# A change to a kernel

A Trainium2 kernel in Tile. Each change is traced through the code before it is run; then its result is given, and at the end why.

## The reference

~~~python
import numpy as np
import jax
import jax.numpy as jnp
def _softmax(x, axis=-1):
    return jax.nn.softmax(x, axis=axis)
def _gelu(x):
    return jax.nn.gelu(x, approximate=True)
def _silu(x):
    return jax.nn.silu(x)
def _sigmoid(x):
    return jax.nn.sigmoid(x)
def _layernorm(x, axis=-1, eps=1e-05):
    m = jnp.mean(x, axis=axis, keepdims=True)
    v = jnp.var(x, axis=axis, keepdims=True)
    return (x - m) / jnp.sqrt(v + eps)
def _scatter_add(tgt, idx, src, axis=0):
    return tgt.at[idx].add(src)
def _segment_sum(src, seg, n):
    return jax.ops.segment_sum(src, seg, n)
kernel_name = 'mk_macaron_d1_jaxref_r4_2dcbd9'
def setup_inputs(seed: int=0):
    np.random.seed(seed)
    _w = jnp.asarray
    def _L0_attn_setup():
        import jax, jax.numpy as jnp
        import numpy as np
        B, S, E, H, KVH = (2, 256, 512, 16, 4)
        D = E // H
        RATIO = H // KVH
        NEG = -1e+30
        EPS = 1e-08
        LAM_INIT = 0.8 - 0.6 * float(np.exp(-0.3 * 0))
        def _rope(t):
            d2 = t.shape[-1]
            theta = 1.0 / 10000.0 ** (jnp.arange(0, d2, 2, dtype=jnp.float32) / d2)
            ang = jnp.arange(t.shape[1], dtype=jnp.float32)[:, None] * theta[None, :]
            cos = jnp.cos(ang)[None, :, None, :]
            sin = jnp.sin(ang)[None, :, None, :]
            tr = t.reshape(*t.shape[:-1], d2 // 2, 2)
            re, im = (tr[..., 0], tr[..., 1])
            out = jnp.stack([re * cos - im * sin, re * sin + im * cos], axis=-1)
            return out.reshape(t.shape)
        key = jax.random.key(seed)
        ks = jax.random.split(key, 10)
        sc = 0.02
        return {'x': jax.random.normal(ks[0], (B, S, E), jnp.float32), 'Wq': jax.random.normal(ks[1], (E, 2 * H * D), jnp.float32) * sc, 'Wk': jax.random.normal(ks[2], (E, 2 * KVH * D), jnp.float32) * sc, 'Wv': jax.random.normal(ks[3], (E, KVH * D), jnp.float32) * sc, 'Wo': jax.random.normal(ks[4], (E, E), jnp.float32) * sc, 'lq1': jax.random.normal(ks[5], (H, D), jnp.float32) * 0.1, 'lq2': jax.random.normal(ks[6], (H, D), jnp.float32) * 0.1, 'lk1': jax.random.normal(ks[7], (H, D), jnp.float32) * 0.1, 'lk2': jax.random.normal(ks[8], (H, D), jnp.float32) * 0.1, 'rms_w': jnp.ones((D,), jnp.float32)}
    _L0_attn_in = _L0_attn_setup()
    def _L0_ffn_setup():
        import jax, jax.numpy as jnp
        import numpy as np
        NUM_EXPERTS = 16
        C = 1.0
        key = jax.random.key(seed)
        k1, k2, k3 = jax.random.split(key, 3)
        b, s, h = (4, 512, 512)
        return {'x': jax.random.normal(k1, (b, s, h), dtype=jnp.float32), 'router_w': jax.random.normal(k2, (h, NUM_EXPERTS), dtype=jnp.float32) * 0.02, 'router_b': jnp.zeros((NUM_EXPERTS,), dtype=jnp.float32), 'expert_w': jax.random.normal(k3, (h, h), dtype=jnp.float32) * 0.02, 'expert_b': jnp.zeros((h,), dtype=jnp.float32)}
    _L0_ffn_in = _L0_ffn_setup()
    _d = {'L0_attn_x': _L0_attn_in['x'], 'L0_attn_Wq': _L0_attn_in['Wq'], 'L0_attn_Wk': _L0_attn_in['Wk'], 'L0_attn_Wv': _L0_attn_in['Wv'], 'L0_attn_Wo': _L0_attn_in['Wo'], 'L0_attn_lq1': _L0_attn_in['lq1'], 'L0_attn_lq2': _L0_attn_in['lq2'], 'L0_attn_lk1': _L0_attn_in['lk1'], 'L0_attn_lk2': _L0_attn_in['lk2'], 'L0_attn_rms_w': _L0_attn_in['rms_w'], 'L0_ffn_router_w': _L0_ffn_in['router_w'], 'L0_ffn_router_b': _L0_ffn_in['router_b'], 'L0_ffn_expert_w': _L0_ffn_in['expert_w'], 'L0_ffn_expert_b': _L0_ffn_in['expert_b']}
    _x0 = _d['L0_attn_x']
    _d['L0_attn_x'] = jax.random.normal(jax.random.fold_in(jax.random.key(seed), 1), (8, 512, 512), dtype=_x0.dtype)
    del _x0
    return _d
def reference(L0_attn_x, L0_attn_Wq, L0_attn_Wk, L0_attn_Wv, L0_attn_Wo, L0_attn_lq1, L0_attn_lq2, L0_attn_lk1, L0_attn_lk2, L0_attn_rms_w, L0_ffn_router_w, L0_ffn_router_b, L0_ffn_expert_w, L0_ffn_expert_b):
    def _L0_attn_ref(x, Wq, Wk, Wv, Wo, lq1, lq2, lk1, lk2, rms_w):
        import jax, jax.numpy as jnp
        import numpy as np
        B, S, E, H, KVH = (2, 256, 512, 16, 4)
        D = E // H
        RATIO = H // KVH
        NEG = -1e+30
        EPS = 1e-08
        LAM_INIT = 0.8 - 0.6 * float(np.exp(-0.3 * 0))
        def _rope(t):
            d2 = t.shape[-1]
            theta = 1.0 / 10000.0 ** (jnp.arange(0, d2, 2, dtype=jnp.float32) / d2)
            ang = jnp.arange(t.shape[1], dtype=jnp.float32)[:, None] * theta[None, :]
            cos = jnp.cos(ang)[None, :, None, :]
            sin = jnp.sin(ang)[None, :, None, :]
            tr = t.reshape(*t.shape[:-1], d2 // 2, 2)
            re, im = (tr[..., 0], tr[..., 1])
            out = jnp.stack([re * cos - im * sin, re * sin + im * cos], axis=-1)
            return out.reshape(t.shape)
        b, s, _ = x.shape
        q = (x @ Wq).reshape(b, s, H, 2 * D)
        k = (x @ Wk).reshape(b, s, KVH, 2 * D)
        v = (x @ Wv).reshape(b, s, KVH, D)
        q = _rope(q)
        k = _rope(k)
        k = jnp.repeat(k, RATIO, axis=2)
        v = jnp.repeat(v, RATIO, axis=2)
        qd = q.reshape(b, s, H, 2, D)
        kd = k.reshape(b, s, H, 2, D)
        energy = jnp.einsum('bqhad,bkhad->bahqk', qd, kd)
        causal = jnp.triu(jnp.ones((s, s), dtype=bool), 1)
        energy = jnp.where(causal, NEG, energy)
        scores = jax.nn.softmax(energy / np.sqrt(D), axis=-1)
        lam = (jnp.exp(jnp.sum(lq1 * lk1, -1)) - jnp.exp(jnp.sum(lq2 * lk2, -1)) + LAM_INIT)[None, :, None, None]
        diff = scores[:, 0] - lam * scores[:, 1]
        diff = jnp.where(causal, NEG, diff)
        diff = jax.nn.softmax(diff, axis=-1)
        att = jnp.einsum('bhqv,bvhd->bqhd', diff, v)
        att = att * jax.lax.rsqrt(jnp.mean(att * att, axis=-1, keepdims=True) + EPS) * rms_w
        att = att * (1.0 - LAM_INIT)
        return att.reshape(b, s, E) @ Wo
    def _L0_ffn_ref(x, router_w, router_b, expert_w, expert_b):
        import jax, jax.numpy as jnp
        import numpy as np
        NUM_EXPERTS = 16
        C = 1.0
        b, s, h = x.shape
        bs = b * s
        k = min(int(bs * C / NUM_EXPERTS), bs)
        xf = x.reshape(bs, h)
        logits = xf @ router_w + router_b
        S = jax.nn.softmax(logits, axis=-1)
        G, idx = jax.lax.top_k(S.T, k)
        tokens = xf[idx]
        out = jnp.einsum('ekh,hd->ekd', tokens, expert_w) + expert_b
        weighted = G[..., None] * out
        y = jnp.zeros((bs, h), dtype=x.dtype).at[idx.reshape(-1)].add(weighted.reshape(-1, h))
        return y.reshape(b, s, h)
    x = L0_attn_x
    x = x + 0.5 * _L0_ffn_ref(_layernorm(x, axis=-1), L0_ffn_router_w, L0_ffn_router_b, L0_ffn_expert_w, L0_ffn_expert_b)
    x = x + _L0_attn_ref(_layernorm(x, axis=-1), L0_attn_Wq, L0_attn_Wk, L0_attn_Wv, L0_attn_Wo, L0_attn_lq1, L0_attn_lq2, L0_attn_lk1, L0_attn_lk2, L0_attn_rms_w)
    x = x + 0.5 * _L0_ffn_ref(_layernorm(x, axis=-1), L0_ffn_router_w, L0_ffn_router_b, L0_ffn_expert_w, L0_ffn_expert_b)
    return x
_drawn_inputs = setup_inputs
def setup_inputs(seed=0):
    import zlib
    import numpy as np
    out = dict(_drawn_inputs(seed))
    spreads = {'L0_attn_rms_w': (1.0, 0.2), 'L0_ffn_router_b': (0.0, 0.8), 'L0_ffn_expert_b': (0.0, 0.1)}
    factors = {'L0_attn_Wq': 8.0,
     'L0_attn_Wk': 8.0,
     'L0_attn_lq1': 8.0,
     'L0_attn_lq2': 8.0,
     'L0_attn_lk1': 8.0,
     'L0_attn_lk2': 8.0}
    for name, (base, spread) in spreads.items():
        noise = np.random.default_rng([zlib.crc32(name.encode()), seed]).standard_normal(out[name].shape)
        drawn = base * np.exp(spread * noise) if base else spread * noise
        out[name] = jnp.asarray(drawn.astype(out[name].dtype))
    for name, factor in factors.items():
        out[name] = (out[name] * factor).astype(out[name].dtype)
    return out
~~~

## The kernel

This version passes the check below. Parts that the changes do not touch are left out, as marked.

~~~python
from contextlib import ExitStack
from types import SimpleNamespace
import concourse.bass as bass
import concourse.tile as tile
from concourse import mybir
from concourse._compat import with_exitstack
from concourse.masks import make_identity
F32 = mybir.dt.float32
I32 = mybir.dt.int32
AF = mybir.ActivationFunctionType
ALU = mybir.AluOpType
AX = mybir.AxisListType
PSUM = bass.MemoryType.PSUM
P = 128
B, S, E = 8, 512, 512
NT = B * S // P
TPB = S // P
EC = E // P
# ... lines 19 to 21 left out
NEXP = 16
TOPK = B * S // NEXP
# ... lines 24 to 27 left out
C_COSQ, C_SINQ, C_COSK, C_SINK = 0, S, 2 * S, 3 * S
C_SWAP = 4 * S
# ... lines 30 to 32 left out
C_ALL = C_SEG + B
@with_exitstack
def macaron_kernel(
# ... lines 36 to 42 left out
    lq1: bass.AP,
    lq2: bass.AP,
    lk1: bass.AP,
    lk2: bass.AP,
# ... lines 47 to 53 left out
):
    nc = tc.nc
    xt = x.rearrange("b (i p) e -> b p i e", p=P)
    outt = out.rearrange("b (i p) e -> b p i e", p=P)
    keep = ctx.enter_context(tc.tile_pool(name="keep", bufs=1))
    x_sb = [keep.tile([P, TPB, E], F32, name=f"x{b}", tag=f"x{b}") for b in range(B)]
    rb_sb = keep.tile([P, NEXP], F32, name="rb_sb")
    nc.gpsimd.dma_start(rb_sb, router_b.partition_broadcast(P))
    cst = keep.tile([P, 2 * S], F32, name="cst")
    cosk, sink = cst[:, :S], cst[:, S:]
    ident = keep.tile([P, P], F32, name="ident")
    make_identity(nc, ident)
    mpos = keep.tile([P, S], F32, name="mpos")
    nc.gpsimd.memset(mpos, 0.0)
    nc.gpsimd.affine_select(
        out=mpos, in_=mpos, compare_op=ALU.is_ge, fill=BIG, base=2 * (S - Q), pattern=[[-2, S]],
        channel_multiplier=1,
    )
    hsum = keep.tile([P, 32], F32, name="hsum")
    nc.gpsimd.memset(hsum, 1.0 / D)
    for base, mult in ((0, 1), (D - 1, -1)):
        nc.gpsimd.affine_select(
            out=hsum, in_=hsum, compare_op=ALU.is_ge, fill=0.0, base=base,
            pattern=[[-D * mult, 32]], channel_multiplier=mult,
        )
    idle = keep.tile([P, 1], F32, name="idle")
    nc.vector.tensor_reduce(
        idle, ident.rearrange("p (c k) -> p c k", c=4)[:, :, 4:], AX.XY, ALU.add
    )
    parity = keep.tile([P, 2], F32, name="parity")
    of_head = ident.rearrange("p (q h) -> p h q", h=2)
    nc.vector.tensor_reduce(parity, of_head, AX.X, ALU.add)
    root_eps = keep.tile([P, 2], F32, name="root_eps")
    nc.vector.tensor_scalar(root_eps, parity, RMS_EPS**0.5, None, ALU.mult)
    both = keep.tile([P, Q], F32, name="both")
    nc.vector.tensor_tensor(both, of_head[:, 0], of_head[:, 1], ALU.add)
    ln_eps = keep.tile([P, 1], F32, name="ln_eps")
    nc.gpsimd.memset(ln_eps, LN_EPS)
    sum4 = keep.tile([P, NEXP], F32, name="sum4")
    def pool(name, side):
        stack = ExitStack()
        p = stack.enter_context(tc.tile_pool(name=name, bufs=1, side=side, reuse_waits="tile"))
        return SimpleNamespace(tile=p.tile, close=stack.close)
    banks = ctx.enter_context(tc.tile_pool(name="ps", bufs=1, space=PSUM))
    turns = {}
    def bank(of, name, shape=(P, S)):
        n = turns[of] = turns.get(of, -1) + 1
# ... lines 101 to 112 stand in the diff
    wq_sb = wpool.tile([P, EC, 2 * H * D], F32, name="wq_sb")
    wk_sb = wpool.tile([P, EC, 2 * KVH * D], F32, name="wk_sb")
    wv_sb = wpool.tile([P, EC, KVH * D], F32, name="wv_sb")
    wo_sb = keep.tile([P, 2, 2, E], F32, name="wo_sb")
    rms_sb = keep.tile([P, 1], F32, name="rms_sb")
    over = keep.tile([P, 2, 4, 2], F32, name="over")
    nc.gpsimd.memset(over, -1.0)
    neglam = over.rearrange("p g (q a) r -> p (g q) a r", a=2)[:, :, 1, :]
    def load_weights():
        nc.sync.dma_start(cst, consts[:, C_COSK:C_SWAP])
        nc.sync.dma_start(wk_sb, wk.rearrange("(c p) n -> p c n", p=P))
# ... lines 124 to 135 left out
    lsum = [keep.tile([P, H], F32, name=f"lsum{n}", tag=f"lsum{n}") for n in range(2)]
    lqk = {}
    def lambda_load(n, a, c):
        def do(pool):
            lqk[n] = [pool.tile([P, H, D], F32, name=f"l{m}t{n}", tag=f"l{m}t") for m in "qk"]
            nc.sync.dma_start(lqk[n][0], a.partition_broadcast(P))
            nc.sync.dma_start(lqk[n][1], c.partition_broadcast(P))
        return do
    def lambda_products(n):
        return lambda pool: nc.gpsimd.tensor_mul(lqk[n][0], lqk[n][0], lqk[n][1])
    def lambda_sums(n):
        return lambda pool: nc.vector.tensor_reduce(lsum[n], lqk[n][0], AX.X, ALU.add)
    def lambda_exp(n):
        return lambda pool: nc.scalar.activation(lsum[n], lsum[n], AF.Exp)
    def lambda_end(wp):
        nc.gpsimd.tensor_sub(lsum[1], lsum[1], lsum[0])
        nc.gpsimd.tensor_scalar(lsum[1], lsum[1], -LAM_INIT, None, ALU.add)
        for h in range(2):
            nc.gpsimd.tensor_scalar(
                lsum[0].rearrange("p (g h r) -> p g h r", g=KVH, h=2)[:, :, h],
                lsum[1].rearrange("p (g h r) -> p g h r", g=KVH, h=2)[:, :, h],
                parity[:, h : h + 1], None, ALU.mult,
            )
        two = lsum[0].rearrange("p (g h r) -> p g h r", g=KVH, h=2)
        nc.gpsimd.tensor_tensor(neglam, two[:, :, 0], two[:, :, 1], ALU.add)
    def scale_wo_rows(wp):
        nc.gpsimd.tensor_scalar(rms_sb, rms_sb, 1.0 - LAM_INIT, None, ALU.mult)
    def scale_wo(q):
        def do(wp):
            nc.gpsimd.tensor_scalar(
                wo_sb[:, q // 2, q % 2], wo_sb[:, q // 2, q % 2], rms_sb, None, ALU.mult
# ... lines 167 to 191 stand in the diff
            held["eb"] = new("we", "eb", [P, E], tag="eb")
            nc.sync.dma_start(held["eb"], expert_b.partition_broadcast(P))
        def load_choice():
            held["sel"] = new("sel", "sel", [P, C_ALL - C_BLK])
            nc.sync.dma_start(held["sel"], consts[:, C_BLK:])
        def stats_tile(b, i):
            if i == 0:
                mvs[b] = tiny.tile([P, TPB, 2], F32, name=f"mv{f}_{b}", tag="mv")
# ... lines 200 to 214 stand in the diff
            stats_root(b)
            stats_shift(b)
        def normalise(b, tiles=range(TPB), engine=nc.gpsimd):
            first = None
            for i in tiles:
                xns[b, i] = new("xn", f"xn{b}_{i}_", [P, E], bufs=4)
                ins = engine.tensor_scalar(
                    xns[b, i], x_sb[b][:, i, :], rstds[b][:, i : i + 1], nmrs[b][:, i : i + 1],
                    ALU.mult, ALU.add,
                )
                first = first or ins
            return first
        def turn_pe(b, i):
            tps[b, i] = bank(at["tp"], f"tp{f}_{b}_{i}")
            xn = xns.pop((b, i))
            for c in range(EC):
                nc.tensor.transpose(
                    tps[b, i][:, c * P : (c + 1) * P], xn[:, c * P : (c + 1) * P], ident
                )
        def turn_put(b, i):
            if b not in buf:
                buf[b] = new(f"y{b}", f"y{b}_", [P, TPB, E])
            nc.scalar.copy(buf[b][:, i, :], tps.pop((b, i)))
        def turn(b, tiles):
# ... lines 239 to 255 stand in the diff
                nc.tensor.matmul(
                    lgs[b][:, i, :], lgT[b][:, i * P : (i + 1) * P], sum4, start=True, stop=True
                )
        def sums_put(b):
            if "l" not in held:
                held["l"] = new("l", "l", [P, B, TPB, NEXP])
            nc.vector.tensor_tensor(
                held["l"][:, b], lgs.pop(b), rb_sb.unsqueeze(1).to_broadcast([P, TPB, NEXP]),
                ALU.add,
            )
        products = [(b, i, c) for b in range(B) for i in range(TPB) for c in range(EC)]
        def product():
            b, i, c = products.pop(0)
            if c == 0:
                held["yps"] = bank(at["y"], f"yps{f}_{b}_{i}")
            nc.tensor.matmul(
                held["yps"], buf[b][:, i, c * P : (c + 1) * P], held["we"][:, c, :],
                start=(c == 0), stop=(c == EC - 1),
            )
            return (b, i, held["yps"]) if c == EC - 1 else None
        def product_put(b, i, yps):
# ... lines 277 to 297 stand in the diff
            nc.vector.tensor_reduce(m2, l3, AX.X, ALU.add)
# ... lines 299 to 316 stand in the diff
                    expert(1)
            def third():
                logits_pe(b)
                logits_put(b)
# ... lines 321 to 342 stand in the diff
            nc.vector.memset(thr, 0)
            gt = new("xn", "gt", [P, S], bufs=4)
            for bit in range(29, -1, -1):
                cand = tiny.tile([P, 1], I32, name=f"cand{f}_{bit}", tag="cand")
                nc.vector.tensor_scalar(cand, thr, 1 << bit, None, ALU.bitwise_or)
                cnt = tiny.tile([P, 1], F32, name=f"cnt{f}_{bit}", tag="cnt")
                nc.vector.tensor_scalar(
                    gt, st, cand.bitcast(F32), None, ALU.is_ge, ALU.add, accum_out=cnt
                )
                tot = bank(at["tot"], f"tot{f}_{bit}", [P, 1])
                nc.tensor.matmul(tot, blk, cnt, start=True, stop=True)
                expert(per_bit[bit % len(per_bit)])
                ge = tiny.tile([P, 1], I32, name=f"ge{f}_{bit}", tag="ge")
                nc.vector.tensor_scalar(ge, tot, TOPK - 0.5, None, ALU.is_ge)
                nc.vector.scalar_tensor_tensor(
# ... lines 358 to 373 stand in the diff
            nc.vector.scalar_tensor_tensor(gt, st, tf, st, ALU.is_ge, ALU.mult)
            need = tiny.tile([P, 1], F32, name=f"need{f}", tag="need", bufs=1)
            nc.vector.tensor_scalar(need, tot, -1.0, float(TOPK), ALU.mult, ALU.add)
            nc.vector.tensor_scalar(need, need, 0.0, None, ALU.max)
            nc.vector.scalar_tensor_tensor(gt, rank, need, gt, ALU.is_le, ALU.mult)
            cps = bank(at["tot"], f"cps{f}", [P, TPB, B])
            for i in range(TPB):
                nc.tensor.matmul(
                    cps[:, i, :], gt[:, i * P : (i + 1) * P], seg, start=True, stop=True
                )
            held["wt"] = tiny.tile([P, TPB, B], F32, name=f"wt{f}", tag="wt", bufs=1)
# ... lines 385 to 391 stand in the diff
    def attention(f0, f1, home, first_end, projections_end, drain):
        QSCALE = -1.0 / float(D) ** 0.5
        def misc(name):
            return bank(MISC, name)
        def norm_steps(at, b, st):
            mv = tiny.tile([P, TPB, 2], F32, name=f"mv{b}", tag="a_mv", bufs=1)
            rstd = tiny.tile([P, TPB], F32, name=f"rstd{b}", tag="a_rstd", bufs=1)
            nmr = tiny.tile([P, TPB], F32, name=f"nmr{b}", tag="a_nmr", bufs=1)
            hs, ps = {}, {}
            def stats(i):
                s6 = tiny.tile([P, 6], F32, name=f"s6_{b}_{i}", tag="a_s6")
                nc.vector.bn_stats(s6, x_sb[b][:, i, :])
                nc.vector.bn_aggr(mv[:, i, :], s6)
            def scale():
                nc.scalar.activation(rstd, mv[:, :, 1], AF.Ln, bias=ln_eps)
                nc.scalar.activation(rstd, rstd, AF.Exp, scale=-0.5)
            def shift():
                nc.vector.scalar_tensor_tensor(
                    nmr, mv[:, :, 0], -1.0, rstd, ALU.mult, ALU.mult
                )
            def apply(i):
                where, tag = home["h"]
                hs[i] = where.tile([P, E], F32, name=f"h{b}_{i}", tag=tag, bufs=2)
                return nc.gpsimd.tensor_scalar(
                    hs[i], x_sb[b][:, i, :], rstd[:, i : i + 1], nmr[:, i : i + 1],
                    ALU.mult, ALU.add,
                )
            def turn(i):
                ps[i] = misc(f"htp{b}_{i}")
                for c in range(EC):
                    nc.tensor.transpose(
                        ps[i][:, c * P : (c + 1) * P], hs[i][:, c * P : (c + 1) * P], ident
                    )
            def put(i):
                if i == 0:
                    st["hT"] = home["hT"].tile([P, EC, S], F32, name=f"hT{b}", tag="hT")
                nc.scalar.copy(
                    st["hT"][:, :, i * P : (i + 1) * P],
                    ps[i].rearrange("p (c t) -> p c t", c=EC),
                )
            for i in range(TPB):
                at((0, 0, 3, 3)[i], "dve", lambda i=i: stats(i))
                at((6, 6, 8, 9)[i], "pool", lambda i=i: apply(i))
                at((7, 8, 9, 10)[i], "short", lambda i=i: turn(i))
                at((7, 8, 9, 10)[i], "act mid", lambda i=i: put(i))
            at(3, "act", scale)
            at(4, "mid", shift)
        def value_steps(at, o, b, st):
            t = {}
            def pe(h):
                if h == 0:
                    t["ps"] = misc(f"vps{b}")
                for i in (2 * h, 2 * h + 1):
                    for c in range(EC):
                        nc.tensor.matmul(
                            t["ps"][:, i * P : (i + 1) * P],
                            st["hT"][:, c, i * P : (i + 1) * P], wv_sb[:, c, :],
                            start=(c == 0), stop=(c == EC - 1),
                        )
            def act():
                st["v"] = home["v"].tile([P, TPB, KVH * D], F32, name=f"v{b}", tag="v", bufs=2)
                nc.scalar.copy(st["v"].rearrange("p i d -> p (i d)"), t["ps"])
# ... lines 454 to 456 left out
        def rope_steps(at, o, b, gp, n, st):
            name = f"r{b}_{gp}_{n}"
# ... lines 459 to 461 left out
            def pe(h):
                if h == 0:
                    t["ps"] = misc(f"{name}_ps")
                for c in (2 * h, 2 * h + 1):
                    nc.tensor.matmul(
                        t["ps"], w[:, c, c0 : c0 + P], st["hT"][:, c, :],
                        start=(c == 0), stop=(c == EC - 1),
                    )
            def place():
                tiles, tag = st["kq"][gp], f"kq{gp}_"
                if n == 0:
                    tiles["k"] = home[f"kq{gp}"].tile([P, S], F32, name=name, tag=f"{tag}k")
                    return tiles["k"]
                h, r = divmod(n - 1, 2)
                if h == 0:
                    tiles[r] = home[f"kq{gp}"].tile([P, S, 2], F32, name=name, tag=f"{tag}{r}")
                return tiles[r][:, :, h]
            def dve():
                f = 1.0 if n == 0 else QSCALE
                out = t["out"] = place()
                nc.vector.scalar_tensor_tensor(out, t["ps"], f, cosk, ALU.mult, ALU.mult)
                by = home["by"].tile([P, S], F32, name=f"{name}_by", tag="by", bufs=2)
                nc.vector.scalar_tensor_tensor(by, t["ps"], -f, sink, ALU.mult, ALU.mult)
                t["sw"] = home["sw"].tile([P, S], F32, name=f"{name}_sw", tag="sw", bufs=2)
                to = t["sw"].rearrange("(h two) t -> two h t", two=2)
                of = by.rearrange("(h two) t -> two h t", two=2)
# ... lines 488 to 495 left out
        def finish_steps(at, os, b, i, st):
# ... lines 497 to 525 left out
            def turn():
                t["f"] = misc(f"{name}_f")
                for c in range(4):
                    for q in range(4):
                        nc.tensor.matmul(
                            t["f"][q * D : (q + 1) * D, c * P : (c + 1) * P],
                            ident[:, 32 * c + q : 32 * c + q + 1].to_broadcast([P, D]), t["r"],
                            start=True, stop=True, tile_position=(0, q * D),
                        )
# ... lines 535 to 572 left out
        def energies(u, js):
# ... lines 574 to 578 left out
            for j in js:
                for r, part in enumerate(u["parts"]):
                    c = j * nr + r
                    nc.vector.tensor_tensor_reduce(
                        out=u["e"][:, j, part.cols],
                        in0=u["sc"][j][:, part.cols], in1=mpos[:, S - part.n :],
                        scale=1.0, scalar=3e38, op0=ALU.add, op1=ALU.min,
# ... lines 586 to 629 left out
        def difference(u):
# ... lines 631 to 639 left out
            for par in range(2):
                for r, part in enumerate(u["parts"]):
                    s = part.cols
                    u["diff"] = nc.vector.tensor_tensor_reduce(
                        out=u["t"][:, par, r * w : r * w + part.n], in0=u["e"][:, 2 * par, s],
                        in1=u["e"][:, 2 * par + 1, s],
                        scale=u["z"][:, 1, 2 * par * nr + r : 2 * par * nr + r + 1], scalar=3e38,
# ... lines 647 to 659 left out
        def turn_pe(u):
            nr, i = u["nr"], u["i"]
            if u["parts"][0].half == 0:
                u["unit"]["eT"] = home["eT"].tile(
                    [P, 2, i + 1, u["pairs"], 2, P], F32, name=f"eT{u['id']}", tag="eT",
                    bufs=2,
# ... lines 666 to 670 left out
            for par in range(2):
                for c in range(i + 1):
                    for r in range(nr):
                        o = (c * nr + r) * P
                        nc.tensor.transpose(
                            u["tp"][par][:, o : o + P],
                            u["t"][:, par, (r * (i + 1) + c) * P : (r * (i + 1) + c + 1) * P], ident,
                        )
        def turn_copy(u, par):
            nr, i, np = u["nr"], u["i"], u["pairs"]
            o = u["unit"]["eT"][:, par]
            s = u["tp"][par][:, : (i + 1) * nr * P]
# ... lines 683 to 690 left out
            else:
                nc.scalar.copy(o, s)
# ... lines 693 to 719 left out
        def placer(k0):
            return lambda o, slot, fn: slots.setdefault((k0 + o, slot), []).append(fn)
        def fill(k, slot, after=None):
            if slot == "act mid":
                fill(k, "act first")
            for fn in slots.pop((k, slot), ()):
                first = fn()
# ... lines 727 to 738 left out
        for b in range(B):
            for gp in range(2):
                starts.append(len(blocks))
                for i in range(TPB):
                    for pairs in ((0, 1),) if i < 2 else ((0,), (1,)):
                        info = {}
                        for halves in ((0, 1),) if i == 0 else ((0,), (1,)):
                            parts, o = [], 0
                            for half in halves:
                                n = i * P + (half + 1) * Q
                                for pair in pairs:
                                    parts.append(SimpleNamespace(
                                        half=half, pair=pair, n=n, cols=slice(o, o + n)
                                    ))
                                    o += n
                            blocks.append(dict(
                                id=f"{b}_{gp}_{i}_{pairs[0]}_{halves[0]}", b=b, gp=gp, i=i,
# ... lines 756 to 759 left out
        starts.append(K)
        sts = {}
        def plan(ph):
            b, gp = divmod(ph, 2)
            at = placer(starts[ph])
            if gp == 0:
                if b < B:
                    for n, o in enumerate((0, 0, 1, 2, 3)):
                        rope_steps(at, o, b, 1, n, sts[b])
                    if b + 1 < B:
# ... lines 770 to 777 stand in the diff
                        rope_steps(at, o, b + 1, 0, n, sts[b + 1])
                    value_steps(at, 3, b + 1, sts[b + 1])
                finish_steps(at, (4, 5, 5, 7, 9), b, 0, sts[b])
                finish_steps(at, (6, 7, 7, 9, 10), b, 1, sts[b])
                if b == B - 1:
                    for n, os in enumerate(EARLY):
                        early_steps(at, n, *os)
        def early_steps(at, b, o_stats, o_root, o_norm, o_turn, o_logits, o_sums, o_prod):
            done = {}
            for i in range(TPB):
                at(o_stats[i], "dve", lambda i=i: f1.stats_tile(b, i))
                at(o_norm[i], "pool", lambda i=i: f1.normalise(b, (i,)))
                at(o_turn[i], "short", lambda i=i: f1.turn_pe(b, i))
                at(o_turn[i], "act mid", lambda i=i: f1.turn_put(b, i))
                def products(i=i):
                    done[i] = [f1.product() for c in range(EC)][-1]
                at(o_prod[i], "long", products)
                at(o_prod[i] + 1, "act first", lambda i=i: f1.product_put(*done[i]))
                at(o_prod[i] + 1, "pool", lambda i=i: f1.product_bias(b, i))
            at(o_root, "act", lambda: f1.stats_root(b))
            at(o_root + 1, "mid", lambda: f1.stats_shift(b))
            at(o_logits, "short", lambda: f1.logits_pe(b))
            at(o_logits, "act mid", lambda: f1.logits_put(b))
            at(o_sums, "short", lambda: f1.sums_pe(b))
            at(o_sums, "dve", lambda: f1.sums_put(b))
        sts[0] = new_batch()
        order = ("short", "long", "long 2", "act mid", "mid", "dve", "act", "pool")
        pre = placer(-20)
        norm_steps(pre, 0, sts[0])
        for n in range(R + 1):
            rope_steps(pre, 12 + n, 0, 0, n, sts[0])
        updates = [(b, i) for b in range(1, B) for i in range(TPB)]
        def update_some(count):
            for _ in range(min(count, len(updates))):
                f0.update(*updates.pop(0))
        for o, count in PRE_UPDATES.items():
            pre(o, "dve", lambda count=count: update_some(count))
        for o, count in PRE_PRODUCTS.items():
            pre(o, "short", lambda count=count: f0.expert(count))
# ... lines 817 to 819 left out
        assert not updates and not f0.products
        first_end()
        value_steps(placer(-2), 0, 0, sts[0])
# ... lines 823 to 826 left out
        def scores_next(k):
            if k + 1 < K:
                blocks[k + 1]["st"] = sts[blocks[k + 1]["b"]]
                scores(blocks[k + 1])
        for k in range(K + 13):
            u = blocks[k] if k < K else None
            u1, uE, u2, u3 = (blocks[k - d] if 0 <= k - d < K else None for d in (1, 2, 3, 4))
            if k in starts:
                ph = starts.index(k)
                if ph == 2 * B - 1:
                    projections_end()
                plan(ph)
                if ph < 2 * B and ph % 2 == 0:
                    sts[ph // 2]["z2"] = tiny.tile(
                        [P, TPB * H], F32, name=f"z2_{ph // 2}", tag="z2"
                    )
            if u is not None:
                u["st"] = sts[u["b"]]
# ... lines 845 to 884 left out
            fill(k, "pool", after=u1 and u1["diff"])
            if k >= K:
                drain(k - K)
        assert not slots, list(slots)
    f0, f1 = ffn(0), ffn(1)
    Y = [f"y{b}" for b in range(B)]
    SMALL = ("xn", "lgT", "l", "mx", "pr")
    CHOICE = ("sel",)
    first_y, first_b, first_s = (
        pool("first_y", "right"), pool("first_b", "right"), pool("first_s", "left")
# ... lines 895 to 910 stand in the diff
        nc.gpsimd.tensor_tensor(sum4, sum4, ident[:, 32 * j : 32 * j + NEXP], ALU.add)
# ... lines 912 to 923 stand in the diff
    first_b.close()
    proj = pool("proj", "left")
    home = dict(
        hT=proj, kq0=proj, by=proj, sw=proj, h=(proj, "sw")
    )
    opened = {}
    def first_end():
        first_y.close()
        opened["out"], opened["blocks"] = pool("out", "right"), pool("blocks", "right")
        home.update(aT=opened["out"], sq=opened["out"], h=(opened["out"], "sq"))
        home.update(dict.fromkeys(("kq1", "v", "e", "t", "eT"), opened["blocks"]))
    def projections_end():
        proj.close()
        wpool.close()
        opened["early"] = pool("early", "left")
        f1.home.update(dict.fromkeys([*Y[:3], "we", *SMALL], opened["early"]))
        f1.at.update(tp=MISC, y=MISC, lgp=MISC, lg=MISC)
        f1.load()
        f1.load_bias()
    def blocks_end():
        opened["blocks"].close()
# ... lines 945 to 974 stand in the diff
            f1.update(b, i)
            if i % part == part - 1:
                tiles = slice(i + 1 - part, i + 1)
                (nc.sync if i % (2 * part) < part else nc.scalar).dma_start(
                    outt[b][:, tiles, :], x_sb[b][:, tiles, :]
                )
    for name in ("late", "out", "early"):
        opened[name].close()
_OUT = ((B, S, E), "float32")
def _constants():
# ... lines 985 to 988 left out
    ang = np.arange(S, dtype=np.float32)[None, :] * theta[(p % (2 * D)) // 2][:, None]
# ... lines 990 to 992 left out
    c[:, C_COSQ : C_COSQ + S], c[:, C_SINQ : C_SINQ + S] = neg * cos, neg * sin
    c[:, C_COSK : C_COSK + S], c[:, C_SINK : C_SINK + S] = cos, sin
    c[p, C_SWAP + (p ^ 1)] = 1.0
    same = p[:, None] % NEXP == p[None, :] % NEXP
    c[:, C_BLK : C_BLK + P] = same
    c[:, C_LOW : C_LOW + P] = same & (p[:, None] // NEXP < p[None, :] // NEXP)
    c[p, C_SEG + p // NEXP] = 1.0
    return c
def kernel(**inputs):
# ... lines 1002 to 1007 left out
    arrays = {
# ... lines 1009 to 1013 left out
        "lq1": a["L0_attn_lq1"],
        "lq2": a["L0_attn_lq2"],
        "lk1": a["L0_attn_lk1"],
        "lk2": a["L0_attn_lk2"],
# ... lines 1018 to 1037 left out
~~~

## The check

Each version is built for the chip and then run in the instruction-level simulator with its race detector on. The run must end, and the outputs must be finite and agree with the reference within bounds. A version can fail by a data race, a semaphore race, a deadlock, NaN or inf, wrong values, a read of memory that it has not written, or a refusal by the build. The simulator fills memory that was never written with NaN and refuses most reads of bytes that still belong to an earlier tile. Tile gives a tile its slot at its first write; tiles of one tag take their slots in the order in which the code first writes them, while other ready work may be reordered; a deadlock over slots is found when the kernel is built. The race detector takes semaphore waits and drains, with what follows from them, as order. Queue order serves between TensorE's matmuls and transposes, except in the row-tile case below; on another engine it does not order a compute instruction's write after an earlier compute instruction's read, whatever the distance. It also counts as data races, when nothing orders them, two engines on one PSUM bank and 32-partition quadrant, reads included; two matmuls from different row tiles of one tiling mode into one bank and quadrant; and two Pool instructions in which different Q7 cores both read or both write the same 16 partitions, the cores being counted from each operand's start partition. A wait on an engine's compute instruction covers its earlier compute instructions. Most reads of SBUF or PSUM bytes last written under another tensor's name are refused, padding included.

## Change 1, to the kernel above

~~~diff
--- before.py
+++ after.py
@@ -101,12 +101,25 @@
         return banks.tile(list(shape), F32, name=name, tag=f"b{of[n % len(of)]}")
     MISC = (6, 7)
     PRE_UPDATES = {4: 2, 5: 1, 6: 1, 7: 1, 8: 1, 9: 1, 10: 1, 11: 2, 12: 2, 13: 3, 14: 3, 15: 3, 16: 3, 17: 4}
-    PRE_PRODUCTS = {0: 4, 5: 3}
+    PRE_PRODUCTS = {0: 8, 1: 2, 5: 8}
+    BESIDE = {1: 4, 2: 2}
     EARLY = [
         ((0, 0, 1, 1), 1, (2, 2, 3, 3), (3, 3, 4, 4), 5, 8, (5, 6, 7, 8)),
         ((2, 2, 3, 3), 3, (5, 5, 6, 6), (6, 7, 7, 8), 9, 10, (9, 10, 11, 12)),
     ]
-    DRAIN = (0, 0, 1, 1, 1, 1, 2, 2, 2, 2, 1, 1, 1)
+    DRAIN = (
+        "A2",
+        "N2 A3",
+        "T2 N3 A4",
+        "L2 T3 N4 A5 A70 A71",
+        "S2 L3 T4 N5",
+        "S3 L4 T5 A6 N6 X",
+        "S4 L5 T6 A72 N70 N71 X",
+        "S5 L6 N72 T70 T71 A73 N73 P0",
+        "S6 T72 L70 X T73 P1 L73 X S7 P2",
+    )
+    LAST = ((0, 1, 1, 2, 3), (3, 4, 4, 5, 6))
+    KEPT = 7
     ctx.enter_context(tc.manual_schedule())
     tiny = ctx.enter_context(tc.tile_pool(name="tiny", bufs=2))
     wpool = pool("weights", "left")
@@ -167,25 +180,27 @@
             )
         return do
     prepare = {
-        0: [lambda_load(0, lq1, lk1)],
-        2: [lambda_products(0)],
-        3: [lambda_sums(0), lambda_load(1, lq2, lk2)],
-        4: [lambda_exp(0)],
-        5: [lambda_products(1), scale_wo_rows],
-        6: [lambda_sums(1), scale_wo(0), scale_wo(1)],
-        7: [lambda_exp(1), lambda_end, scale_wo(2), scale_wo(3)],
+        6: [lambda_products(0)],
+        7: [lambda_sums(0), lambda_load(1, lq2, lk2)],
+        8: [lambda_exp(0), scale_wo_rows],
+        9: [scale_wo(0), scale_wo(1)],
+        B + 2: [lambda_products(1), lambda_sums(1), lambda_exp(1), lambda_end, scale_wo(2), scale_wo(3)],
     }
     def ffn(f):
         home, at = {}, {}
-        buf, mvs, rstds, nmrs, xns, tps, lgps, lgT, lgs, held = ({} for _ in range(10))
+        buf, mvs, rstds, nmrs, xns, tps, lgps, lgT, lgs, held, kept = ({} for _ in range(11))
         def new(kind, name, shape, dtype=F32, tag=None, **kw):
             return home[kind].tile(list(shape), dtype, name=f"{name}{f}", tag=tag or kind, **kw)
         def load():
+            load_router()
+            load_expert()
+        def load_router():
             held["rwp"] = new("we", "rwp", [P, EC, 32], tag="rwp")
             nc.vector.memset(held["rwp"], 0.0)
             nc.sync.dma_start(
                 held["rwp"][:, :, :NEXP], router_w.rearrange("(c p) n -> p c n", p=P)
             )
+        def load_expert():
             held["we"] = new("we", "we", [P, EC, E])
             nc.sync.dma_start(held["we"], expert_w.rearrange("(c p) n -> p c n", p=P))
         def load_bias():
@@ -200,15 +215,24 @@
             s6 = tiny.tile([P, 6], F32, name=f"s6{f}_{b}_{i}", tag="s6")
             nc.vector.bn_stats(s6, x_sb[b][:, i, :])
             nc.vector.bn_aggr(mvs[b][:, i, :], s6)
-        def stats_root(b):
-            rstds[b] = tiny.tile([P, TPB], F32, name=f"rstd{f}_{b}", tag="rstd", bufs=3)
-            nc.scalar.activation(rstds[b], mvs[b][:, :, 1], AF.Ln, bias=ln_eps)
-            nc.scalar.activation(rstds[b], rstds[b], AF.Exp, scale=-0.5)
-        def stats_shift(b):
-            nmrs[b] = tiny.tile([P, TPB], F32, name=f"nmr{f}_{b}", tag="nmr", bufs=3)
+        def stats_root(b, tiles=range(TPB)):
+            if tiles[0] == 0:
+                rstds[b] = tiny.tile([P, TPB], F32, name=f"rstd{f}_{b}", tag="rstd", bufs=3)
+            r = rstds[b][:, tiles[0] : tiles[-1] + 1]
+            v = mvs[b][:, tiles[0] : tiles[-1] + 1, 1]
+            nc.scalar.activation(r, v, AF.Ln, bias=ln_eps)
+            nc.scalar.activation(r, r, AF.Exp, scale=-0.5)
+        def stats_shift(b, tiles=range(TPB)):
+            if tiles[0] == 0:
+                nmrs[b] = tiny.tile([P, TPB], F32, name=f"nmr{f}_{b}", tag="nmr", bufs=3)
+            i = slice(tiles[0], tiles[-1] + 1)
             nc.vector.scalar_tensor_tensor(
-                nmrs[b], mvs[b][:, :, 0], -1.0, rstds[b], ALU.mult, ALU.mult
+                nmrs[b][:, i], mvs[b][:, i, 0], -1.0, rstds[b][:, i], ALU.mult, ALU.mult
             )
+        def stats_all(b):
+            for i in range(TPB):
+                stats_tile(b, i)
+            stats_root(b)
         def stats(b):
             for i in range(TPB):
                 stats_tile(b, i)
@@ -239,17 +263,21 @@
             for i in tiles:
                 turn_pe(b, i)
                 turn_put(b, i)
-        def logits_pe(b):
-            lgps[b] = bank(at["lgp"], f"lgp{f}_{b}")
+        def logits_pe(b, tiles=range(TPB)):
+            if tiles[0] == 0:
+                lgps[b] = bank(at["lgp"], f"lgp{f}_{b}")
             xT = buf[b].rearrange("p i (c t) -> p c i t", c=EC)
             for c in range(EC):
                 nc.tensor.matmul(
-                    lgps[b][32 * c : 32 * (c + 1), :], held["rwp"][:, c, :], xT[:, c], start=True,
+                    lgps[b][32 * c : 32 * (c + 1), tiles[0] * P : (tiles[-1] + 1) * P],
+                    held["rwp"][:, c, :], xT[:, c, tiles[0] : tiles[-1] + 1], start=True,
                     stop=True, tile_position=(0, 32 * c),
                 )
-        def logits_put(b):
-            lgT[b] = new("lgT", f"lgT{b}_", [P, S], bufs=2)
-            nc.scalar.copy(lgT[b], lgps.pop(b))
+        def logits_put(b, tiles=range(TPB)):
+            if tiles[0] == 0:
+                lgT[b] = new("lgT", f"lgT{b}_", [P, S], bufs=2)
+            t = slice(tiles[0] * P, (tiles[-1] + 1) * P)
+            nc.scalar.copy(lgT[b][:, t], lgps[b][:, t])
         def sums_pe(b):
             lgs[b] = bank(at["lg"], f"lg{f}_{b}", [P, TPB, NEXP])
             for i in range(TPB):
@@ -277,21 +305,34 @@
             nc.scalar.copy(buf[b][:, i, :], yps)
         def product_bias(b, i):
             return nc.gpsimd.tensor_tensor(buf[b][:, i, :], buf[b][:, i, :], held["eb"], ALU.add)
+        def keep(count=B * TPB * EC):
+            for _ in range(min(count, len(products))):
+                b, i, c = products.pop(0)
+                if c == 0:
+                    kept[b, i] = bank(at["kept"], f"kps{f}_{b}_{i}")
+                    nc.tensor.matmul(
+                        kept[b, i], ident[0:1, 0:1].to_broadcast([1, P]), held["eb"][0:1, :],
+                        start=True, stop=False,
+                    )
+                nc.tensor.matmul(
+                    kept[b, i], buf[b][:, i, c * P : (c + 1) * P], held["we"][:, c, :],
+                    start=False, stop=(c == EC - 1),
+                )
         def expert(count):
             for _ in range(count):
-                done = product() if products else None
+                done = product() if len(products) > EC * at.get("keep", 0) else None
                 if done:
                     product_put(*done)
                     product_bias(*done[:2])
-        def softmax(h):
-            if h == 0:
+        def softmax(b0, b1):
+            if b0 == 0:
                 held["mx"] = new("mx", "mx", [P, B, TPB])
                 held["pr"] = new("pr", "pr", [P, TPB, B, NEXP])
-            s = slice(4 * h, 4 * h + 4)
+            s, n = slice(b0, b1), b1 - b0
             l, m = held["l"][:, s], held["mx"][:, s]
             l3 = l.rearrange("p b i n -> p (b i) n")
             m2 = m.rearrange("p b i -> p (b i)")
-            ml = m2.unsqueeze(2).to_broadcast([P, 16, NEXP])
+            ml = m2.unsqueeze(2).to_broadcast([P, n * TPB, NEXP])
             nc.vector.tensor_reduce(m2, l3, AX.X, ALU.max)
             nc.vector.tensor_tensor(l3, l3, ml, ALU.subtract)
             nc.scalar.activation(l3, l3, AF.Exp)
@@ -299,18 +340,17 @@
             nc.vector.reciprocal(m2, m2)
             nc.vector.tensor_tensor(
                 held["pr"][:, :, s].rearrange("p i b n -> p b i n"), l,
-                m.unsqueeze(3).to_broadcast([P, 4, TPB, NEXP]), ALU.mult,
+                m.unsqueeze(3).to_broadcast([P, n, TPB, NEXP]), ALU.mult,
             )
-        def arrive(b, soon=-1):
+        def arrive(b):
             def first():
                 turn(b, (0, 1))
                 if b > 0:
                     expert(2)
             def second():
                 turn(b, (2, 3))
-                ahead = 2 if b > soon else 1
-                if b + ahead < B:
-                    stats(b + ahead)
+                if b + 2 < B:
+                    stats(b + 2)
                 if b + 1 < B:
                     normalise(b + 1)
                 if b > 0:
@@ -321,22 +361,19 @@
                 expert(1 if b > 0 else 4)
                 sums_pe(b)
                 sums_put(b)
-                if b == soon:
-                    stats(b + 2)
                 if b == 5:
-                    softmax(0)
+                    softmax(0, 4)
             return first, second, third
-        def search(per_bit, behind):
+        def search(before, per_bit, behind):
             blk, low = held["sel"][:, :P], held["sel"][:, P : 2 * P]
             seg = held["sel"][:, C_SEG - C_BLK : C_SEG - C_BLK + B]
-            softmax(1)
-            expert(6)
+            expert(before[0])
             tp = bank(at["tp"], f"tps{f}", [P, TPB, P])
             for i in range(TPB):
                 nc.tensor.transpose(
                     tp[:, i, :], held["pr"][:, i].rearrange("p b n -> p (b n)"), ident
                 )
-            expert(2)
+            expert(before[1])
             st = new("xn", "sT", [P, S], bufs=4)
             nc.vector.tensor_copy(st, tp.rearrange("p i t -> p (i t)"))
             thr = tiny.tile([P, 1], I32, name=f"thr{f}", tag="thr", bufs=1)
@@ -358,16 +395,17 @@
                     thr, ge, bit, thr, ALU.logical_shift_left, ALU.bitwise_or
                 )
             tf = thr.bitcast(F32)
+            beside = keep if "kept" in at else expert
             cg = tiny.tile([P, 1], F32, name=f"cg{f}", tag="cg", bufs=1)
             ce = tiny.tile([P, 1], F32, name=f"ce{f}", tag="ce", bufs=1)
             eq = new("xn", "eq", [P, S], bufs=4)
             nc.vector.tensor_scalar(eq, st, tf, None, ALU.is_equal, ALU.add, accum_out=ce)
             nc.vector.tensor_scalar(gt, st, tf, None, ALU.is_gt, ALU.add, accum_out=cg)
-            expert(behind[0])
+            beside(behind[0])
             tot = bank(at["tot"], f"tote{f}", [P, 1])
             nc.tensor.matmul(tot, low, ce, start=True, stop=False)
             nc.tensor.matmul(tot, blk, cg, start=False, stop=True)
-            expert(behind[1])
+            beside(behind[1])
             rank = new("xn", "rank", [P, S], bufs=4)
             nc.vector.tensor_tensor_scan(rank, eq, eq, 0.0, ALU.add, ALU.max)
             nc.vector.tensor_tensor(rank, rank, eq, ALU.mult)
@@ -385,7 +423,7 @@
             nc.vector.tensor_scalar(held["wt"], cps, 0.5, None, ALU.mult)
         def update(b, i):
             nc.vector.scalar_tensor_tensor(
-                x_sb[b][:, i, :], buf[b][:, i, :], held["wt"][:, i, b : b + 1],
+                x_sb[b][:, i, :], kept.get((b, i), buf[b][:, i, :]), held["wt"][:, i, b : b + 1],
                 x_sb[b][:, i, :], ALU.mult, ALU.add,
             )
         return SimpleNamespace(**{n: v for n, v in locals().items() if n != "f"})
@@ -770,8 +808,8 @@
                         sts[b + 1] = new_batch()
                         norm_steps(at, b + 1, sts[b + 1])
                 if b > 0:
-                    finish_steps(at, (0, 1, 2, 4, 5), b - 1, 2, sts[b - 1])
-                    finish_steps(at, (3, 5, 5, 7, 8), b - 1, 3, sts[b - 1])
+                    finish_steps(at, (0, 1, 2, 4, 5) if b < B else LAST[0], b - 1, 2, sts[b - 1])
+                    finish_steps(at, (3, 5, 5, 7, 8) if b < B else LAST[1], b - 1, 3, sts[b - 1])
             else:
                 if b + 1 < B:
                     for n, o in enumerate((0, 1, 1, 2, 4)):
@@ -895,16 +933,23 @@
     )
     f0.home.update(dict.fromkeys([*Y[1:], "we"], first_y), y0=first_b)
     f0.home.update(dict.fromkeys(SMALL + CHOICE, first_s))
-    f0.at.update(tp=(0, 1), y=(2, 3, 4), lgp=(5,), lg=(6,), tot=(7,))
+    f0.at.update(tp=(0, 1, 3, 4), y=(2,), lgp=(5,), lg=(6,), tot=(7,))
     nc.scalar.preload_act_table_set("natural_log_exp_and_others")
     for i in range(TPB):
         nc.sync.dma_start(x_sb[0][:, i, :], xt[0][:, i, :])
-    f0.load()
+    f0.load_router()
     for b in range(1, B):
-        nc.sync.dma_start(x_sb[b], xt[b])
+        if b < B - 1:
+            nc.sync.dma_start(x_sb[b], xt[b])
+        else:
+            for i in range(TPB):
+                nc.sync.dma_start(x_sb[b][:, i, :], xt[b][:, i, :])
+        if b == 1:
+            f0.load_expert()
         if b == 2:
             f0.load_bias()
     f0.load_choice()
+    lambda_load(0, lq1, lk1)(first_s)
     load_weights()
     nc.gpsimd.tensor_copy(sum4, ident[:, :NEXP])
     for j in range(1, 4):
@@ -912,12 +957,33 @@
     f0.stats(0)
     f0.normalise(0, (0, 1), nc.vector)
     f0.normalise(0, (2, 3))
-    for b in range(B):
-        for part in f0.arrive(b, soon=1):
-            part()
+    f0.stats_all(1)
+    for b in range(B + 2):
+        if b > 1:
+            f0.sums_pe(b - 2)
+        if 0 < b <= B:
+            f0.logits_pe(b - 1)
+            f0.logits_put(b - 1)
+        if b + 1 < B:
+            f0.stats_shift(b + 1)
+            f0.normalise(b + 1, (0, 1), nc.vector if b + 2 == B else nc.gpsimd)
+            f0.normalise(b + 1, (2, 3))
+        if b < B:
+            f0.turn(b, range(TPB))
+        f0.expert(BESIDE.get(b, 0))
+        if b + 2 < B:
+            f0.stats_all(b + 2)
+        if b > 1:
+            f0.sums_put(b - 2)
+        if b == B:
+            f0.softmax(0, 4)
         for fn in prepare.get(b, ()):
             fn(first_s)
-    f0.search((2, 3), (2, 4))
+    f0.at.update(tp=(0, 1), y=(2, 3, 4))
+    f0.softmax(4, 8)
+    f0.search((6, 2), (3,), (2, 4))
+    for fn in prepare[B + 2]:
+        fn(first_s)
     for i in range(TPB):
         f0.update(0, i)
     first_s.close()
@@ -945,30 +1011,42 @@
         opened["late"] = pool("late", "right")
         f1.home.update(dict.fromkeys([*Y[3:], *CHOICE], opened["late"]))
         f1.load_choice()
-    rest = [part for b in range(len(EARLY), B) for part in f1.arrive(b)]
     def drain(k):
         if k == 0:
             f1.at.update(tp=(0, 1), y=(2, 3))
-        b = len(EARLY) + k
-        if k < 2:
-            for i in range(TPB):
-                f1.stats_tile(b, i)
-        if 0 < k < 3:
-            f1.stats_root(b - 1)
-            f1.stats_shift(b - 1)
-        if k == 1:
-            f1.normalise(b - 1)
-        if k == 4:
+        if k == 3:
             blocks_end()
             f1.at.update(lgp=(4,), lg=(5,))
-        for _ in range(DRAIN[k]):
-            rest.pop(0)()
+        for step in DRAIN[k].split() if k < len(DRAIN) else ():
+            what, b, tiles = step[0], int(step[1:2] or 0), range(TPB)
+            if len(step) > 2:
+                tiles = (int(step[2]),)
+            if what == "A":
+                for i in tiles:
+                    f1.stats_tile(b, i)
+                if len(step) < 3 or tiles[0] > 1:
+                    of = tiles if tiles[0] != 2 else (0, 1, 2)
+                    f1.stats_root(b, of)
+                    f1.stats_shift(b, of)
+            elif what == "N":
+                f1.normalise(b, tiles, nc.vector if tiles[0] == 3 else nc.gpsimd)
+            elif what == "T":
+                f1.turn(b, tiles)
+            elif what == "L":
+                of = tiles if len(step) < 3 or tiles[0] else (0, 1, 2)
+                f1.logits_pe(b, of)
+                f1.logits_put(b, of)
+            elif what == "S":
+                f1.sums_pe(b)
+                f1.sums_put(b)
+            elif what == "X":
+                f1.expert(1)
+            elif what == "P":
+                f1.softmax(*((0, 4), (4, 7), (7, 8))[b])
     attention(f0, f1, home, first_end, projections_end, drain)
-    f1.at.update(y=(2, 3, 6), tot=(7,))
-    for part in rest:
-        part()
-    f1.search((2,), (0, 2))
-    f1.expert(len(f1.products))
+    f1.at.update(y=(2, 3, 6), tot=(7,), keep=KEPT, kept=(0, 1, 4, 5, 2, 3, 6))
+    f1.search((2, 2), (2,), (1, 3))
+    f1.keep()
     for b in range(B):
         part = 1 if b in (0, B - 1) else 2
         for i in range(TPB):
~~~

### Trace

1. Hunks in order.
- Constants: `PRE_PRODUCTS` becomes `{0: 8, 1: 2, 5: 8}`. `BESIDE`, `LAST` and `KEPT` are new, and `DRAIN` becomes step strings.
- `prepare`: the lambda work moves later, with key 10 run after the search.
- `load` is split. `stats_root`, `stats_shift`, `logits_pe` and `logits_put` take `tiles` (tags mv, rstd, nmr, lgT; bank lgp).
- New `keep`: bias plus product accumulated in PSUM, held in `kept`. `expert` leaves `EC * keep` products. `softmax(b0, b1)` and `search(before, ...)` get new arguments.
- `update` may read PSUM. Late finishes use `LAST`.
- Prologue loop: `range(B + 2)`, tp on banks 0,1,3,4 and y on bank 2, `normalise(b + 1)` ahead of `turn(b)`, tag xn with 4 slots.
- Drain: `blocks_end` at k=3. Tail: kept banks 0,1,4,5,2,3,6.

2. Product count for f0. The total is 8*4*4 = 128. `BESIDE` issues 4+2 = 6, `before` 6+2 gives 14, and 30 bits of 3 give 104. Then 2+4 gives 110 and 8+2+8 gives 128. `assert not updates and not f0.products` holds. Updates total 28. The first, at offset 4, is for batch 1, whose products ended in the search. Batch 7 is updated at offset 17, after offset 5 finished its products. Group (0,1) straddles the change to `y=(2,3,4)`. Its tile is `held["yps"]` in bank 2, and the new rotation also starts at bank 2, but only after `product_put` has read the old tile.

3. Product count for f1. Early steps take 32, and the four `X` entries take (2,0) whole, leaving 92. `search((2, 2), (2,), ...)` takes 4 and then 60, leaving 28 = `EC * KEPT`, so no group is cut by the limit in `expert`. `keep(1)` opens (6,1), `keep(3)` closes it, and `f1.keep()` does the other 24. Banks are (6,1)→0, (6,2)→1, (6,3)→4, (7,0)→5, (7,1)→2, (7,2)→3, (7,3)→6. Bank 7 stays with `tot` and `cps`. Seven tiles in seven distinct banks need no slot back before the updates. Banks 0 and 1 last held `tps`, copied into `st` or read by `copy` long before.

4. Is the bias matmul legal and right? `ident[0:1, 0:1].to_broadcast([1, P])` is a K=1 row of ones, and `held["eb"][0:1, :]` is 512 fp32. The output is [128,512], one bank. It has `start=True` and the products follow with `start=False`, so they add, as the Trainium skill's PSUM page states. Every quadrant and column is written by it first. The bias matmul, with K=1 and its operands at partition 0, uses only the first row group, and the products use the full array; between the bias and the products no two different row tiles of one mode meet in the bank. `update` then has one PSUM input and one SBUF input on VectorE, which is allowed. `kept.get` evaluates `buf[b]` as a default, which exists. In f0 `kept` is empty.

5. Does the name `keep` hide the pool? Only inside `ffn`, where the printed allocations go through `new`, `tiny` and `bank`. `wo_sb`, `lsum` and others are allocated outside.

6. Prologue, tag xn. At b=0 the slots hold xn0_0..3. `f0.normalise(1, ...)` stands before `f0.turn(0, ...)`, so xn1_0 needs a slot whose reader comes later in the code. Is this a slot cycle? xn1_0 on Pool waits for the transposes of xn0_0 on TensorE. Those need xn0_0 (written by DVE earlier) and bank 0 (free). Nothing on PE or ACT up to that point needs xn1. The wait is on Pool's queue, and ready work on the other queues may be scheduled past it.

7. Middle trip b=4. PE order is `sums_pe(2)`, `logits_pe(3)`, `turn(4)`. Bank 6 was read by `sums_put(1)` in trip 3, and bank 5 by `logits_put(2)`. The transposes read xn4, written in trip 3. Pool's xn5_0 waits for xn4_0's transposes, which wait for tp banks freed by ACT copies of trip 3. ACT's `stats_root(5)` in trip 3 waits only on DVE's trip 3 statistics. No edge returns to Pool's xn5.

8. Trip b=6 puts `normalise(7, (0, 1))` on DVE. DVE waits for PE's `turn(6)`. Ahead of it on PE stand `sums_pe(4)`, needing `sums_put(3)` from trip 5, and `logits_pe(5)`. Neither needs a later DVE instruction. ACT copies for turn(6) follow `logits_put(5)`, with no need of trip 6 DVE work. The cycle does not form. Trips 8 and 9 only do logits(7), sums(6) and sums(7).

9. Other rotations in the prologue. mv has 2 slots: `stats_shift(b + 1)` reads before `stats_all(b + 2)` writes. rstd and nmr have 3. lgT has 2: `sums_pe(b - 2)` precedes `logits_put(b - 1)`. `softmax(0, 4)` at b=8 follows `sums_put(6)`, and `softmax(4, 8)` follows `sums_put(7)`.

10. Product overwrites. At b=1 `expert(4)` rewrites buf[0] tile 0 after `logits_pe(0)` of the same trip, so logits read the normalised input. `we` is loaded after x1 and `eb` after x2, ahead of use by data dependency.

11. Lambda work. Load 0 precedes products at 6, then sums(0) at 7, followed by load 1 into the same tags, freed by the sums. exp(0) is at 8. Key 10 runs after search and before `first_s.close()`. `lambda_end` therefore sees both exps.

12. Drain, statistics. mv order is 2,3,4,5,7,6: mv7 is taken at A70, mv6 takes mv5's slot after shift(5), and mv7 stays until A73. A72 roots tiles 0..2 and creates rstd7; A73 writes column 3. Could rstd7 displace a live one? The order 2,3,4,5,6,7 on three slots gives it rstd4's, used by N4 two or more steps earlier.

13. Drain, xn and logits. T2 precedes N3, T3 precedes N4, and T6 precedes N70 and N71. N72 is the third live tile and N73 comes after T70 and T71. L70 covers tiles 0..2 after T72, and L73 covers tile 3. L73's `start=True` clears bits, not data, and columns 0..383 have been copied by then. S7 reads the whole lgT7. P1 uses batches 4..6 after S6; P2 uses 7 after S7.

14. `blocks_end` at k=3. The last lag is 4, so block K-1 has its last visit at K+3, and `drain` is called after it. Batch 3's buffer, in `late`, is first written by T3 right after. Bank 4 is given to L2 at K+3. Last attention readers of banks 4 and 5 stand in omitted lines. The visible finish for tile 3 begins at offset 3, ahead of the drain.

15. `LAST`. Tile 2 of batch 7 ends at K+4 and A72 reads it at K+6. Tile 3 ends at K+7 and A73 reads it in the same trip, in the drain, which stands behind it. The gap from third to fourth offset falls from 2 to 1; the body of `finish_steps` is mostly omitted, so an intra-step order there cannot be closed. The other offsets keep gaps already used elsewhere.

16. Weighing. Counts, banks and slots close. The riskiest access is xn1_0's write ahead of xn0_0's transposes, closed by PE's `turn(0)` depending on nothing behind Pool's or DVE's waiting write. The remaining risk is in omitted lines around K+3 to K+6, and in how strictly `manual_schedule` treats code order over slots. A pass is forecast; a deadlock would be the next likeliest end.

Verdict before the run: it passes the check (chance of passing: 72 in 100).

### Result

The version passed the check.

## Why change 1 passed

A near version produced NaN or inf:

~~~text
NonfiniteError: tps0_723 has 32768 nan elements, 50%
~~~

From that version to this one:

~~~diff
--- before.py
+++ after.py
@@ -981,4 +981,5 @@
             fn(first_s)
     f0.at.update(tp=(0, 1), y=(2, 3, 4))
+    f0.softmax(4, 8)
     f0.search((6, 2), (3,), (2, 4))
     for fn in prepare[B + 2]:
~~~

The easiest place to break is the second half of `held["pr"]`. The change takes `softmax(1)` out of `search` and no longer calls `arrive`, which held `softmax(0)`, so each caller must now fill all eight batches itself. `softmax(b0, b1)` writes only `held["pr"][:, :, s]` with `s = slice(b0, b1)`. For f0, `f0.softmax(0, 4)` runs at `b == B`, and `f0.softmax(4, 8)` stands after the loop, when `sums_put(7)` is done, just before `f0.search(...)`. For f1, the drain's P0, P1 and P2 cover (0, 4), (4, 7) and (7, 8), each after the sums it needs.

The near version lacks only `f0.softmax(4, 8)`. `search` transposes `held["pr"][:, i]` with (b n) becoming the partition, so batches 4 to 7, 16 experts each, land on partitions 64 to 127 of `tps0`. That is 64 × 4 × 128 = 32768 of 65536 elements, the 50% of the message. The rule comes from the check: memory never written holds NaN. Tile orders a read after the writes that stand before it in the code; it cannot supply a missing one. On a chip the same omission would rank stale bytes (not run).

The trace in hindsight. The forecast was right. Step 9 closed the deciding place in one clause, "`softmax(4, 8)` follows `sums_put(7)`". It never said that `search` had lost its own softmax, and step 16 ranked the xn slots as riskiest instead.

False: step 8, "Trips 8 and 9 only do logits(7), sums(6) and sums(7)". Trip 8 also runs `softmax(0, 4)` and `prepare[8]`, and trip 9 runs `prepare[9]`.

The counts of steps 2, 3, 12 and 13 recount correctly. Step 6 rested on a guess about how ready work passes a waiting slot, and steps 14 and 15 on left-out lines. The pass settles these: no slot deadlock when the kernel was built, and in the simulator no harm from the tighter `LAST` offsets.

To carry over. When a change moves a producing call out of a shared function and gives it a range argument, check for each caller that the ranges together cover everything the consumer reads, and that the last one stands before it.
